# A change to a kernel

A Trainium2 kernel in raw Bass. Each change is traced through the code before it is run; then its result is given, and at the end why.

## The inputs

From the reference program:

~~~python
kernel_name = 'mk_metaformer_d2_conv_nhwc512_r4_b62b75'
~~~

The reference program's inputs, by name, type and shape:

~~~text
x: float32 [2, 16, 64, 128]
L0_conv_pos_bias: float32 [8, 64, 7]
L0_conv_W_qkv: float32 [128, 384]
L0_conv_W_out: float32 [128, 128]
L0_ffn_gate_w: float32 [8, 128]
L0_ffn_gate_b: float32 [8]
L0_ffn_sw1: float32 [2, 512, 128]
L0_ffn_sb1: float32 [2, 512]
L0_ffn_sw2: float32 [2, 128, 512]
L0_ffn_sb2: float32 [2, 128]
L0_ffn_rw1: float32 [8, 512, 128]
L0_ffn_rb1: float32 [8, 512]
L0_ffn_rw2: float32 [8, 128, 512]
L0_ffn_rb2: float32 [8, 128]
L1_conv_mask: float32 [1, 16, 1, 64, 64]
L1_conv_Wq: float32 [128, 128]
L1_conv_bq: float32 [128]
L1_conv_Wk: float32 [128, 128]
L1_conv_bk: float32 [128]
L1_conv_Wv: float32 [128, 128]
L1_conv_bv: float32 [128]
L1_conv_Wp: float32 [128, 128]
L1_conv_bp: float32 [128]
L1_conv_pos_bias: float32 [8, 64, 64]
L1_ffn_gate_w: float32 [8, 128]
L1_ffn_base_w1: float32 [8, 256, 128]
L1_ffn_spline_w1: float32 [8, 256, 128, 8]
L1_ffn_scaler_w1: float32 [8, 256, 128]
L1_ffn_base_w2: float32 [8, 256, 128]
L1_ffn_spline_w2: float32 [8, 256, 128, 8]
L1_ffn_scaler_w2: float32 [8, 256, 128]
L1_ffn_base_w3: float32 [8, 128, 256]
L1_ffn_spline_w3: float32 [8, 128, 256, 8]
L1_ffn_scaler_w3: float32 [8, 128, 256]
~~~

## The kernel

This version passes the check below. Parts that the changes do not touch are left out, as marked.

~~~python
from contextlib import ExitStack
import concourse.bass as bass
import numpy as np
from concourse import mybir
F32 = mybir.dt.float32
U32 = mybir.dt.uint32
F32R = mybir.dt.float32r
I32 = mybir.dt.int32
ACT = mybir.ActivationFunctionType
ALU = mybir.AluOpType
X = mybir.AxisListType.X
P = 128
TOKENS = 2048
TILES = TOKENS // P
GROUP = 4
TURNS = TILES // GROUP
HEADS = 8
DK = 16
PAIRS = HEADS // 2
BLK = 64
NEIGH = 3
FAR = -1.0e30
WINDOWS = 16
EXPERTS = 8
# ... lines 25 to 39 left out
SLOT_TILES = CHOICES * TOKENS // P + EXPERTS - 1
SPARE = P
PAIRED = CHOICES * TILES
KNOTS_PER_UNIT = 2.5
# ... lines 44 to 47 left out
C_ID = 0
C_HEAD = C_ID + P
C_HALF = C_HEAD + HEADS
C_UPPER = C_HALF + 2
# ... lines 52 to 58 left out
C_END = C_SPARE + 1
class Count:
    def __init__(self, sem, per_turn, credit=0):
        self.sem, self.per_turn, self.credit = sem, per_turn, credit
    def give_credit(self, eng):
        eng.sem_inc(self.sem, self.credit)
    def wait(self, eng, turn, n):
        eng.wait_ge(self.sem, turn * self.per_turn + (self.credit + n))
class TileCount:
    def __init__(self, sem, times=1, unroll=2, before=2):
        self.sem, self.times, self.unroll = sem, times, unroll
        self.credit = before * times
    def give_credit(self, eng):
        eng.sem_inc(self.sem, self.credit)
    def wait(self, eng, turn, n, part=None):
        done = self.times if part is None else part + 1
        eng.wait_ge(self.sem, turn * (self.unroll * self.times) + (n * self.times + done + self.credit))
class Chain:
    def __init__(self, eng, sem, turn=0, per_turn=0, done=0):
        self.eng, self.sem, self.turn, self.per_turn, self.done = eng, sem, turn, per_turn, done
    def after(self, ins):
        ins.then_inc(self.sem, 1)
        self.done += 1
        self.eng.wait_ge(self.sem, self.turn * self.per_turn + self.done if self.per_turn else self.done)
def layer_norm_stats(sb, sem, tag, x_sb, eps, stats=None, arrivals=None):
    taken = stats is not None
    if not taken:
        stats = sb(f"{tag}_stats", [P, TILES, 6])
    moments = sb(f"{tag}_moments", [P, TILES, 2])
    dev = sb(f"{tag}_dev", [P, TILES])
    rstd = sb(f"{tag}_rstd", [P, TILES])
    s_stats, s_mom, s_dev, s_rstd = (sem(f"{tag}_{n}") for n in ("s_stats", "s_mom", "s_dev", "s_rstd"))
    def vector(eng):
        if not taken:
            for t in range(TILES):
                if arrivals is not None and t % GROUP == 0:
                    eng.wait_ge(arrivals[t // GROUP], 16)
                eng.bn_stats(stats[:, t, :], x_sb[:, t, :]).then_inc(s_stats, 1)
        for t in range(TILES):
            if not taken:
                eng.wait_ge(s_stats, t + 1)
            eng.bn_aggr(moments[:, t, :], stats[:, t, :]).then_inc(s_mom, 1)
        eng.wait_ge(s_mom, TILES)
        eng.tensor_scalar(dev[:, :], moments[:, :, 1], eps, None, ALU.add).then_inc(s_mom, 1)
        eng.wait_ge(s_dev, 1)
        eng.reciprocal(rstd[:, :], dev[:, :]).then_inc(s_rstd, 1)
        eng.wait_ge(s_rstd, 1)
    def scalar(eng):
        eng.preload_act_table(ACT.Sqrt)
        eng.wait_ge(s_mom, TILES + 1)
        eng.activation(dev[:, :], dev[:, :], ACT.Sqrt).then_inc(s_dev, 1)
# ... lines 110 to 120 stand in the diff
            return own.enter_context(nc.sbuf_tensor(f"{tag}_{name}", shape, dt))
        def two(name, shape):
            return [sb(f"{name}{i}", shape) for i in range(2)]
        def ps(name, shape):
            return own.enter_context(nc.psum_tensor(f"{tag}_{name}", shape, F32))
# ... lines 126 to 422 stand in the diff
    level = sb(f"{tag}_level", shape)
    rank = sb(f"{tag}_rank", [P, TILES, EXPERTS])
    other = scores.unsqueeze(2).to_broadcast(shape)
    own = scores.unsqueeze(3).to_broadcast(shape)
    first = earlier.rearrange("p (a b) -> p a b", b=EXPERTS).unsqueeze(1).to_broadcast(shape)
    eng.tensor_tensor(above[:, :, :, :], other, own, ALU.is_gt)
    chain.after(eng.tensor_tensor(level[:, :, :, :], other, own, ALU.is_equal))
    chain.after(eng.tensor_tensor(level[:, :, :, :], level[:, :, :, :], first, ALU.mult))
    chain.after(eng.tensor_tensor(above[:, :, :, :], above[:, :, :, :], level[:, :, :, :], ALU.add))
    chain.after(eng.tensor_reduce(rank[:, :, :], above[:, :, :, :], X, ALU.add))
    return rank
def gelu_experts(nc, ctx, x_sb, consts, d, pool_work, to_clear, stats):
    ident = consts[:, C_ID:C_ID + P]
    with ExitStack() as own:
        def sb(name, shape, dt=F32):
            return own.enter_context(nc.sbuf_tensor(f"f0_{name}", shape, dt))
        def ps(name, shape):
            return own.enter_context(nc.psum_tensor(f"f0_{name}", shape, F32))
        def sem(name):
            return ctx.enter_context(nc.semaphore(f"f0_{name}"))
        ALL = EXPERTS + SHARED
        moments, rstd, stats_vector, stats_scalar = layer_norm_stats(sb, sem, "ln", x_sb, 1e-5, stats)
        xn = sb("xn", [P, TILES, P])
# ... lines 446 to 448 left out
        probs = sb("probs", [P, TILES, EXPERTS])
        top = sb("top", [P, TILES])
        mix = sb("mix", [P, TILES, ALL])
# ... lines 452 to 457 left out
        ps_up = [ps(f"ps_up{i}", [P, GROUP * P]) for i in range(4)]
        ps_dn = [ps(f"ps_dn{i}", [P, GROUP, P]) for i in range(2)]
        ps_free = [ps(f"ps_free{i}", [P, GROUP, P]) for i in range(2)]
# ... lines 461 to 464 left out
        STEPS = 2 * TURNS
# ... lines 466 to 469 left out
        normed = sem("normed")
        turned = sem("turned")
# ... lines 472 to 475 left out
        mixed = sem("mixed")
# ... lines 477 to 483 left out
        measured = sem("measured")
# ... lines 485 to 487 left out
        added = Count(sem("added"), STEPS * GROUP, credit=2 * GROUP)
        cols = Count(sem("cols"), 2)
# ... lines 490 to 492 left out
        with nc.Block() as block:
# ... lines 494 to 505 left out
            def _(eng):
# ... lines 507 to 509 left out
                for g in range(TURNS + 1):
                    if g >= 1:
                        eng.wait_ge(turned_out, g)
                    if g < TURNS:
                        for t in range(GROUP):
                            eng.wait_ge(normed, g * GROUP + t + 1)
                            mm = eng.transpose(ps_t[:, t, :], xn[:, g * GROUP + t, :], ident)
                        mm.then_inc(turned, 1)
                    if g >= 1:
                        for t in range((g - 1) * GROUP, g * GROUP):
                            mm = eng.matmul(ps_g[:, t, :], nT[:, t, :], gate[:, 0:EXPERTS], start=True, stop=True)
                mm.then_inc(gated, 1)
                def turn_mix(g):
                    eng.wait_ge(mixed, 1)
                    if g >= 1:
                        eng.wait_ge(mixT_out, g)
                    for t in range(GROUP):
                        mm = eng.transpose(ps_t[0:ALL, t, :], mix[:, g * GROUP + t, :], ident)
                    mm.then_inc(mixT_mm, 1)
                def output_biases(g):
# ... lines 530 to 532 left out
                    for t in range(GROUP):
                        mm = eng.matmul(ps_free[g % 2][:, t, :], mixT[:, g * GROUP + t, :], b2[:, :],
                                        start=True, stop=True)
                    mm.then_inc(b2_mm, 1)
                def go_up(i, s):
# ... lines 538 to 540 left out
                    for c in range(CH0):
                        acted.wait(eng, i, s * CH0 + c + 1 - 4)
                        for j, (wj, nj) in enumerate(PARTS):
                            mm = eng.matmul(ps_up[c][:, :], w_parts[a][wj][:, c * P:(c + 1) * P],
                                            n_parts[nj][:, g * GROUP:(g + 1) * GROUP, :],
                                            start=(j == 0), stop=(j == len(PARTS) - 1))
                        mm.then_inc(up.sem, 1)
                def go_down(i, s):
                    a, g = divmod(s, TURNS)
                    acted.wait(eng, i, (s + 1) * CH0)
                    added.wait(eng, i, (s - 1) * GROUP)
                    for t in range(GROUP):
                        for c in range(CH0):
                            mm = eng.matmul(ps_dn[s % 2][:, t, :], hid[s % 2][:, c, t * P:(t + 1) * P],
                                            wt[a][:, FF0 + c * P:FF0 + (c + 1) * P],
                                            start=(c == 0), stop=(c == CH0 - 1))
                    mm.then_inc(down.sem, 1)
# ... lines 558 to 573 left out
            def _(eng):
                down.give_credit(eng)
                stats_scalar(eng)
                for g in range(TURNS):
                    eng.wait_ge(turned, g + 1)
# ... lines 579 to 581 left out
                eng.activation(probs[:, :, :], probs[:, :, :], ACT.Exp).then_inc(s_exp, 1)
                eng.preload_act_table(ACT.Gelu)
                def pair_of_experts(i):
                    for s in range(STEPS):
                        a = s // TURNS
                        down.wait(eng, i, s - 1)
                        for c in range(CH0):
                            up.wait(eng, i, s * CH0 + c + 1)
                            eng.activation(hid[s % 2][:, c, :], ps_up[c][:, :], ACT.Gelu,
                                           bias=wt[a][:, 2 * FF0 + c:2 * FF0 + c + 1]).then_inc(acted.sem, 1)
# ... lines 592 to 604 left out
            def _(eng):
                stats_vector(eng)
                for t in range(TILES):
                    eng.tensor_scalar(xn[:, t, :], x_sb[:, t, :], moments[:, t, 0:1], rstd[:, t:t + 1],
                                      ALU.subtract, ALU.mult).then_inc(normed, 1)
# ... lines 610 to 654 left out
                def measure(s):
                    added.wait(eng, HALF - 1, (s + 1) * GROUP)
                    for t in range((s - TURNS) * GROUP, (s - TURNS + 1) * GROUP):
                        eng.bn_stats(stats[:, t, :], x_sb[:, t, :]).then_inc(measured, 1)
# ... lines 659 to 692 left out
    def work(eng):
        eng.dma_start(pos1[:, :, :], d["pos1"]).then_inc(s_tab, 16)
        eng.dma_start(mask1[:, :, :], d["mask1"]).then_inc(s_tab, 16)
        eng.wait_ge(s_tab, 32)
        shape = [P, PAIRS, 2, BLK]
        for n in range(WINDOWS // 2):
            eng.tensor_tensor(window_bias[:, n, :, :].rearrange("p (h b) k -> p h b k", b=2),
                              pos1[:, :, :].unsqueeze(2).to_broadcast(shape),
                              mask1[:, 2 * n:2 * n + 2, :].unsqueeze(1).to_broadcast(shape), ALU.add)\
               .then_inc(s_added, 1)
        with eng.Fori(0, EXPERTS // 2) as i:
            for a in range(2):
                at = bass.ds(2 * i + a, 1)
                eng.dma_start(raw[a][:, :], d["experts1"][at, :, :]).then_inc(loaded[a].sem, 16)
                eng.dma_start(scal[a][:, :], d["scalers1"][at, :, :]).then_inc(loaded[a].sem, 16)
            for a in range(2):
                loaded[a].wait(eng, i, 32)
                eng.sem_inc(gate, 1)
                first = raw[a][:, 0:BASES * 2 * FF1].rearrange("p (c o) -> p c o", c=BASES)
                eng.tensor_tensor(first, first, scal[a][:, 0:SCAL12].unsqueeze(1)
                                  .to_broadcast([P, BASES, 2 * FF1]), ALU.mult).then_inc(scaled.sem, 1)
                last = raw[a][:, W12:].rearrange("p (k c o) -> p k c o", k=CH1, c=FEAT)
                eng.tensor_tensor(last[:, :, 0:BASES, :], last[:, :, 0:BASES, :],
                                  scal[a][:, SCAL12:].rearrange("p (k o) -> p k o", k=CH1)
                                  .unsqueeze(2).to_broadcast([P, CH1, BASES, P]), ALU.mult)\
                   .then_inc(scaled.sem, 1)
                scaled.wait(eng, i, 2 * a + 1)
                eng.tensor_tensor(first[:, 0:FOLDS, :], first[:, 0:FOLDS, :], first[:, FOLDS:, :], ALU.subtract)\
                   .then_inc(prepared.sem, 1)
                scaled.wait(eng, i, 2 * a + 2)
                for k in range(CH1):
                    eng.tensor_tensor(last[:, k, 0:FOLDS, :], last[:, k, 0:FOLDS, :], last[:, k, FOLDS:BASES, :],
                                      ALU.subtract).then_inc(prepared.sem, 1)
                prepared.wait(eng, i, 3 * a + 3)
                rows = bass.ds((2 * i + a) * P, P)
                eng.dma_start(w12_dram[rows, :], raw[a][:, 0:W12]).then_inc(stored[a].sem, 16)
                eng.dma_start(w3_dram[rows, :], raw[a][:, W12:]).then_inc(stored[a].sem, 16)
            for a in range(2):
                stored[a].wait(eng, i, 32)
        eng.wait_ge(s_added, WINDOWS // 2)
# ... lines 733 to 736 left out
def route(nc, ctx, x_sb, consts, d, normed_dram, out, slots, lots, stats):
    ident = consts[:, C_ID:C_ID + P]
    with ExitStack() as own:
        def sb(name, shape, dt=F32):
            return own.enter_context(nc.sbuf_tensor(f"rt_{name}", shape, dt))
        def ps(name, shape):
            return own.enter_context(nc.psum_tensor(f"rt_{name}", shape, F32))
        def sem(name):
            return ctx.enter_context(nc.semaphore(f"rt_{name}"))
        moments, rstd, stats_vector, stats_scalar = layer_norm_stats(sb, sem, "ln", x_sb, 1e-5, stats)
        wide = [P, TILES, EXPERTS]
        xn = sb("xn", [P, TILES, P])
# ... lines 749 to 756 left out
        total = sb("total", wide)
# ... lines 758 to 760 left out
        before = sb("before", [P, EXPERTS, EXPERTS])
# ... lines 762 to 781 left out
        normed = sem("normed")
        turned = sem("turned")
# ... lines 784 to 935 left out
    def wait(self, eng, turn, n):
        eng.wait_ge(self.sems[n % 2], turn * 16 + (16 * (n // 2 + 1) + self.credit))
def spline_experts(nc, ctx, consts, ident, normed_dram, out, w12_dram, w3_dram, slots, lots):
    with ExitStack() as own:
        def sb(name, shape, dt=F32):
            return own.enter_context(nc.sbuf_tensor(f"kan_{name}", shape, dt))
        def ps(name, shape):
            return own.enter_context(nc.psum_tensor(f"kan_{name}", shape, F32))
        def sem(name):
            return ctx.enter_context(nc.semaphore(f"kan_{name}"))
# ... lines 946 to 948 left out
        def count(name, times=1):
# ... lines 950 to 977 left out
        px.turned = count("xturned")
        ps_x = [ps(f"ps_x{i}", [P, P]) for i in range(2)]
# ... lines 980 to 993 left out
        LAST = SLOT_TILES - 1
# ... lines 995 to 1009 left out
        with nc.Block() as block:
# ... lines 1011 to 1042 left out
                def step(turn, n):
                    fetch12(turn, n + 2)
                    if exists(turn, n - 2):
                        fetch3(turn, n)
# ... lines 1047 to 1051 left out
                def turn_x(turn, n):
                    if exists(turn, n):
                        in_x.wait(eng, turn, n)
                        px.copied.wait(eng, turn, n - 2)
                        eng.transpose(ps_x[n % 2][:, :], slot_x[n % 2][:, :], ident).then_inc(px.turned.sem, 1)
# ... lines 1057 to 1088 left out
                def step(turn, n):
                    layer3(turn, n - 2)
                    turn_x(turn, n + 3)
                    layers12(turn, n + 1)
# ... lines 1093 to 1096 left out
            def _(eng):
# ... lines 1098 to 1109 left out
                def distances(part, turn, n):
                    part.spread.wait(eng, turn, n)
                    t = part.t[n % 2][:, :, :]
                    eng.activation(t, t, ACT.Abs, bias=minus_reach).then_inc(part.dist.sem, 1)
                def squares(part, turn, n):
                    part.inside.wait(eng, turn, n)
                    part.summed.wait(eng, turn, n - 1)
# ... lines 1117 to 1124 left out
                def x_spread(turn, n):
                    if exists(turn, n):
                        px.turned.wait(eng, turn, n)
                        px.ready.wait(eng, turn, n - 2)
                        eng.activation(px.u[n % 2][:, :], ps_x[n % 2][:, :], ACT.Copy).then_inc(px.copied.sem, 1)
# ... lines 1130 to 1139 left out
                def half(turn, n):
                    px.used.wait(eng, turn, n)
                    ph.copied.wait(eng, turn, n - 1)
                    eng.activation(h1[:, :], ps_h[n % 2][:, 0:CH1, :], ACT.Copy).then_inc(h1_ok.sem, 1)
# ... lines 1144 to 1157 left out
                def step(turn, n):
                    half(turn, n)
                    x_squares(turn, n + 2)
                    x_silu(turn, n + 2)
                    x_spread(turn, n + 3)
                    x_distances(turn, n + 3)
                    store(turn, n - 2)
                    spread(ph, turn, n)
                    distances(ph, turn, n)
                    silu(ph, turn, n)
                    squares(ph, turn, n)
# ... lines 1169 to 1172 left out
            def _(eng):
# ... lines 1174 to 1179 left out
                def inside(part, turn, n):
                    part.dist.wait(eng, turn, n)
                    t = part.t[n % 2][:, :, :]
                    eng.tensor_scalar(t, t, REACH, REACH, ALU.min, ALU.subtract).then_inc(part.inside.sem, 1)
                def bases(part, turn, n):
# ... lines 1185 to 1187 left out
                    eng.scalar_tensor_tensor(near, t, 1.0, near, ALU.add, ALU.mult).then_inc(part.cubed.sem, 1)
                    part.used.wait(eng, turn, n - 2)
                    part.cubed.wait(eng, turn, n)
                    eng.scalar_tensor_tensor(part.f[n % 2][:, FOLDS:, :], near, 0.0, far, ALU.min, ALU.subtract)\
                       .then_inc(part.summed.sem, 1)
                    part.summed.wait(eng, turn, n)
                    for j in range(FOLDS):
                        ins = eng.scalar_tensor_tensor(part.f[n % 2][:, j, :], part.u[n % 2][:, :],
                                                       (FIRST_MIDDLE + j) / KNOTS_PER_UNIT,
                                                       part.f[n % 2][:, FOLDS + j, :], ALU.is_lt, ALU.mult)
                    ins.then_inc(part.ready.sem, 1)
# ... lines 1199 to 1217 left out
                def step(turn, n):
                    product(turn, n)
                    x_bases(turn, n + 2)
                    x_inside(turn, n + 3)
                    inside(ph, turn, n)
                    bases(ph, turn, n)
                tiles(eng, step)
            @block.gpsimd
            def _(eng):
                for c in (tokens_ok, slots_ok, out_y):
                    c.give_credit(eng)
                def gather_x(turn, n):
                    if exists(turn, n):
                        px.turned.wait(eng, turn, n - 2)
# ... lines 1232 to 1236 left out
                        eng.indirect_dma_start(out=slot_x[n % 2][:, :], out_offset=None, in_=normed_dram,
                                               in_offset=bass.IndirectOffsetOnAxis(ap=tokens_x[n % 2][:, 0:1], axis=0))\
                           .then_inc(in_x.of(n), 16)
                def slots_of(turn, n):
                    if exists(turn, n):
                        eng.tensor_copy(slots_y[n % 2][:, :].unsqueeze(1), slots[:, bass.ds(2 * turn + n, 1), :])\
# ... lines 1243 to 1247 left out
                def scatter_y(turn, n):
                    if exists(turn, n):
# ... lines 1250 to 1252 left out
                        eng.indirect_dma_start(
                            out=out, out_offset=bass.IndirectOffsetOnAxis(ap=slots_y[n % 2][:, 0:1], axis=0),
                            in_=y_sb[n % 2][:, :], in_offset=None, compute_op=ALU.add).then_inc(scattered.sem, 16)
                for n in range(4):
                    gather_x(0, n)
                def step(turn, n):
                    landed_y(turn, n - 3)
                    slots_of(turn, n - 1)
                    gather_x(turn, n + 4)
                    scatter_y(turn, n - 2)
                tiles(eng, step)
# ... lines 1264 to 1268 left out
def build(nc, d, out, stop=9):
    with ExitStack() as ctx:
        def sb(name, shape, dt=F32):
            return ctx.enter_context(nc.sbuf_tensor(name, shape, dt))
        def sem(name):
            return ctx.enter_context(nc.semaphore(name))
        x_sb = sb("x_sb", [P, TILES, P])
        consts = sb("consts", [P, C_END])
        ident = consts[:, C_ID:C_ID + P]
# ... lines 1278 to 1287 left out
        with ExitStack() as own:
            bias0 = own.enter_context(nc.sbuf_tensor("bias0", [P, HEADS, BLK], F32))
            pads0 = own.enter_context(nc.sbuf_tensor("pads0", [P, HEADS, 2 * NEIGH], F32))
            filled = sem("filled")
            def load0(eng):
                for g in range(TURNS):
                    at = slice(g * GROUP, (g + 1) * GROUP)
                    eng.dma_start(x_sb[:, at, :], d["x"].rearrange("(t p) c -> p t c", p=P)[:, at, :])\
                       .then_inc(s_x[g], 16)
                eng.dma_start(consts[:, :], d["consts"]).then_inc(s_c, 16)
                eng.dma_start(w0_sb[:, :], d["w0"]).then_inc(s_w0, 16)
                eng.dma_start(bias0[:, :, :], d["bias0"]).then_inc(s_w0, 16)
                eng.dma_start(pads0[:, :, :], d["pads0"]).then_inc(s_w0, 16)
            def arrived0(eng):
                eng.wait_ge(s_c, 16)
                eng.wait_ge(s_w0, 48)
            def fill0(eng, logits):
                for lg in logits:
# ... lines 1306 to 1312 stand in the diff
        w3_dram = nc.dram_tensor("w3_dram", (EXPERTS * P, W3), F32).ap()
        normed_dram = nc.dram_tensor("normed_dram", (TOKENS + SPARE, P), F32).ap()
        window_bias = sb("window_bias", [P, WINDOWS // 2, HEADS, BLK])
        slots = sb("slots", [P, SLOT_TILES, 2], U32)
        lots = sb("lots", [P, SLOT_TILES], U32)
        with ExitStack() as own:
            work = spline_weights(nc, lambda name, shape: own.enter_context(nc.sbuf_tensor(f"sw_{name}", shape, F32)),
                                  lambda name: sem(f"sw_{name}"), d, w12_dram, w3_dram, window_bias)
# ... lines 1321 to 1340 stand in the diff
def constants():
    c = np.zeros((P, C_END), np.float32)
    lane = np.arange(P)
    c[:, C_ID:C_ID + P] = np.eye(P)
    c[lane, C_HEAD + lane // DK] = DK ** -0.5
    c[lane, C_HALF + lane // DK % 2] = 1.0
    c[:, C_UPPER:C_UPPER + P] = lane[:, None] < lane[None, :]
    c[:, C_ONES:C_ONES + P] = 1.0
    e = np.arange(EXPERTS)
    c[:, C_EARLIER:C_TILE] = (e[None, :] < e[:, None]).reshape(1, -1)
# ... lines 1351 to 1356 left out
def layouts(i):
    a = {k: np.asarray(v) for k, v in i.items()}
    f = np.float32
    d = {"x": a["x"].reshape(TOKENS, P), "consts": constants()}
    wqkv = a["L0_conv_W_qkv"]
    d["w0"] = np.concatenate([wqkv, a["L0_conv_W_out"]], 1)
    keys = np.full((HEADS, BLK, BLK + 2 * NEIGH), FAR, f)
    for s in range(BLK):
        keys[:, s, s:s + 2 * NEIGH + 1] = a["L0_conv_pos_bias"][:, s, :]
    rows = keys.reshape(PAIRS, 2 * BLK, -1).transpose(1, 0, 2)
    rows = np.repeat(rows, 2, 1)
    d["bias0"] = rows[:, :, NEIGH:NEIGH + BLK]
    d["pads0"] = np.concatenate([rows[:, :, :NEIGH], rows[:, :, NEIGH + BLK:]], 2)
# ... lines 1370 to 1381 left out
    d["rows1"] = np.tile(np.concatenate([a["L1_conv_bv"], a["L1_conv_bp"]]), (P, 1))
    d["pos1"] = a["L1_conv_pos_bias"].reshape(PAIRS, P, BLK).transpose(1, 0, 2)
    mask = a["L1_conv_mask"].reshape(WINDOWS, BLK, BLK).transpose(1, 0, 2)
# ... lines 1385 to 1395 left out
def kernel(**inputs):
    import concourse.bacc as bacc
    from concourse.bass_utils import run_bass_kernel_spmd as run
# ... lines 1399 to 1404 left out
    r = run(nc, [{f"in_{n}": a for n, a in arrays.items()}], core_ids=[0])
    return r.results[0]["out"][:TOKENS].reshape(2, 16, 64, P)
~~~

## The check

Each version is built for the chip and then run in the instruction-level simulator with its race detector on. The run must end, and the outputs must be finite and agree with the reference within bounds. A version can fail by a data race, a semaphore race, a deadlock, NaN or inf, wrong values, a read of memory that it has not written, or a refusal by the build. The simulator fills memory that was never written with NaN and refuses most reads of bytes that still belong to an earlier tile.

## Change 1, to the kernel above

~~~diff
--- before.py
+++ after.py
@@ -110,11 +110,8 @@
     return moments, rstd, vector, scalar
 def attention(nc, sem, tag, x_sb, consts, load, arrived, keys, bias_of, fill, w, eps, next_stats,
               x_stats=None, x_arrivals=None):
-    LAG = 4
-    V_BUFFERS = LAG
+    V_BUFFERS = 4
     ident = consts[:, C_ID:C_ID + P]
-    head_scales = consts[:, C_HEAD:C_HEAD + HEADS]
-    half_of = [consts[:, C_HALF + i:C_HALF + i + 1] for i in range(2)]
     bq, bk, bv, bp = w.get("bq"), w.get("bk"), w.get("bv"), w.get("bp")
     with ExitStack() as own:
         def sb(name, shape, dt=F32):
@@ -126,297 +123,266 @@
         moments, rstd, stats_vector, stats_scalar = layer_norm_stats(sb, sem, "ln", x_sb, eps, x_stats, x_arrivals)
         xn = two("xn", [P, P])
         xnT = two("xnT", [P, P])
-        qT = two("qT", [P, P])
         kT = two("kT", [P, P])
-        v = [sb(f"v{i}", [P, P]) for i in range(V_BUFFERS)]
-        q_heads = two("q_heads", [P, 2, HEADS, BLK])
+        v = [sb(f"v{i}", [P, 2, P]) for i in range(V_BUFFERS)]
+        q_heads = two("q_heads", [P, 2, 2, BLK])
         logits = two("logits", [P, HEADS, keys])
         probs = two("probs", [P, HEADS, keys])
         weights = two("weights", [P, HEADS, BLK])
         probsT = two("probsT", [P, PAIRS, P])
-        top = two("top", [P, HEADS])
+        below = two("below", [P, HEADS])
         total = two("total", [P, HEADS])
         zT = two("zT", [P, P])
-        ps_x = ps("ps_x", [P, P])
-        ps_out = ps("ps_out", [P, 1, P])
+        q_scale = sb("q_scale", [P, 2])
+        q_bias = sb("q_bias", [P, 2])
+        ps_S = ps("ps_S", [P, PAIRS, 2, 2 * P])
+        ps_Z = ps("ps_Z", [P, 2, GROUP, P])
+        ps_P = ps("ps_P", [P, PAIRS, P])
         ps_qkv = ps("ps_qkv", [P, 3, P])
-        ps_S = [ps(f"ps_S{i}", [P, HEADS, BLK]) for i in range(2)]
-        ps_P = ps("ps_P", [P, PAIRS, P])
-        ps_Z = [ps(f"ps_Z{b}", [P, P]) for b in range(2)]
-        def tile_count(name):
-            return TileCount(sem(name), unroll=LAG, before=LAG)
-        normed = tile_count("normed")
-        turned = tile_count("turned")
-        xnT_ok = tile_count("xnT_ok")
-        proj = tile_count("proj")
-        q_ok = tile_count("q_ok")
-        k_ok = tile_count("k_ok")
-        v_copied = tile_count("v_copied")
-        v_ok = tile_count("v_ok") if bv is not None else v_copied
-        heads_ok = tile_count("heads_ok")
-        scored = tile_count("scored")
-        biased = tile_count("biased")
-        topped = tile_count("topped")
-        shifted = tile_count("shifted")
-        exped = tile_count("exped")
-        summed = tile_count("summed")
-        inv = tile_count("inv")
-        norm_p = tile_count("norm_p")
-        probs_turned = tile_count("probs_turned")
-        probsT_ok = tile_count("probsT_ok")
-        mixed = tile_count("mixed")
-        z_half = tile_count("z_half")
-        z_ok = tile_count("z_ok")
-        out_done = tile_count("out_done")
-        based = tile_count("based")
-        added = tile_count("added")
-        measured = TileCount(sem("measured"), unroll=LAG, before=0)
+        ps_x = ps_Z[:, 0, 2, :]
+        ps_out = ps_Z[:, 1, 2, :]
+        normed = sem("normed")
+        turned = sem("turned")
+        xnT_ok = sem("xnT_ok")
+        proj = sem("proj")
+        q_ready = sem("q_ready")
+        q_ok = sem("q_ok")
+        k_ok = sem("k_ok")
+        zeroed = sem("zeroed")
+        v_ok = sem("v_ok")
+        scored = sem("scored")
+        biased = sem("biased")
+        topped = sem("topped")
+        exped = sem("exped")
+        inv = sem("inv")
+        norm_p = sem("norm_p")
+        probs_turned = sem("probs_turned")
+        probsT_ok = sem("probsT_ok")
+        mixed = sem("mixed")
+        z_ok = sem("z_ok")
+        out_done = sem("out_done")
+        based = sem("based")
+        added = sem("added")
+        measured = sem("measured")
         gate = sem("gate")
-        assert TILES % LAG == 0
-        def steps(eng, step):
-            for n in range(LAG):
-                step(0, n)
-            with eng.Fori(0, TILES // LAG - 1) as i:
-                for n in range(LAG, 2 * LAG):
-                    step(i, n)
-            for n in range(LAG, 2 * LAG):
-                step(TILES // LAG - 1, n)
+        LAST = 7
         def stage(work):
-            def run(turn, n):
-                if not isinstance(turn, int) or 0 <= LAG * turn + n < TILES:
-                    work(turn, n)
+            def run(n):
+                if 0 <= n < TILES:
+                    work(n)
             return run
-        def tile(turn, n):
-            return bass.ds(LAG * turn + n, 1)
+        def after(eng, count, n):
+            if n >= 0:
+                eng.wait_ge(count, n + 1)
         with nc.Block() as block:
             @block.sync
             def _(eng):
                 load(eng)
             @block.tensor
             def _(eng):
-                for c in (xnT_ok, q_ok, k_ok, v_copied, biased, probsT_ok, z_ok, added):
-                    c.give_credit(eng)
                 arrived(eng)
                 @stage
-                def turn_x(turn, n):
-                    normed.wait(eng, turn, n)
-                    xnT_ok.wait(eng, turn, n - 1)
-                    eng.transpose(ps_x[:, :], xn[n % 2][:, :], ident).then_inc(turned.sem, 1)
-                @stage
-                def project(turn, n):
-                    xnT_ok.wait(eng, turn, n)
-                    for c in (q_ok, k_ok, v_copied):
-                        c.wait(eng, turn, n - 1)
+                def turn_x(n):
+                    after(eng, normed, n)
+                    after(eng, xnT_ok, n - 1)
+                    eng.transpose(ps_x, xn[n % 2][:, :], ident).then_inc(turned, 1)
+                @stage
+                def project(n):
+                    after(eng, xnT_ok, n)
+                    for c in (q_ok, k_ok, v_ok):
+                        after(eng, c, n - 1)
                     x, to = xnT[n % 2][:, :], ps_qkv
                     eng.matmul(to[:, 0, :], w["wq"], x, start=True, stop=True)
                     eng.matmul(to[:, 1, :], w["wk"], x, start=True, stop=True)
-                    eng.matmul(to[:, 2, :], x, w["wv"], start=True, stop=True).then_inc(proj.sem, 1)
-                @stage
-                def score(turn, n):
-                    heads_ok.wait(eng, turn, n)
-                    k_ok.wait(eng, turn, n)
-                    biased.wait(eng, turn, n - 2)
-                    for hp in range(PAIRS):
-                        for b in range(2):
-                            mm = eng.matmul(ps_S[n % 2][:, 2 * hp + b, :],
-                                            q_heads[n % 2][:, b, 2 * hp:2 * hp + 2, :],
-                                            kT[n % 2][:, b * BLK:(b + 1) * BLK], start=True, stop=True)
-                    mm.then_inc(scored.sem, 1)
-                @stage
-                def turn_probs(turn, n):
-                    norm_p.wait(eng, turn, n)
-                    probsT_ok.wait(eng, turn, n - 1)
+                    eng.matmul(to[:, 2, :], x, w["wv"], start=True, stop=True).then_inc(proj, 1)
+                @stage
+                def score(n):
+                    after(eng, q_ok, n)
+                    after(eng, k_ok, n)
+                    after(eng, biased, n - 2)
+                    for b in range(2):
+                        for hp in range(PAIRS):
+                            rows = slice(2 * DK * hp, 2 * DK * (hp + 1))
+                            mm = eng.matmul(ps_S[:, hp, n % 2, b * BLK:(b + 1) * BLK],
+                                            q_heads[n % 2][rows, b, :, :],
+                                            kT[n % 2][rows, b * BLK:(b + 1) * BLK], start=True, stop=True)
+                    mm.then_inc(scored, 1)
+                @stage
+                def turn_probs(n):
+                    after(eng, norm_p, n)
+                    after(eng, probsT_ok, n - 1)
                     for hp in range(PAIRS):
                         mm = eng.transpose(ps_P[:, hp, :], weights[n % 2][:, 2 * hp:2 * hp + 2, :], ident)
-                    mm.then_inc(probs_turned.sem, 1)
-                @stage
-                def mix(turn, n):
-                    probsT_ok.wait(eng, turn, n)
-                    v_ok.wait(eng, turn, n)
-                    z_ok.wait(eng, turn, n - 1)
+                    mm.then_inc(probs_turned, 1)
+                @stage
+                def mix(n):
+                    after(eng, probsT_ok, n)
+                    after(eng, v_ok, n)
+                    after(eng, z_ok, n - 2)
                     eng.sem_inc(gate, 1)
                     for hp in range(PAIRS):
                         cols = slice(2 * DK * hp, 2 * DK * (hp + 1))
                         for b in range(2):
                             rows = slice(b * BLK, (b + 1) * BLK)
-                            mm = eng.matmul(ps_Z[b][cols, :], v[n % V_BUFFERS][rows, cols],
-                                            probsT[n % 2][rows, hp, :], start=True, stop=True)
-                    mm.then_inc(mixed.sem, 1)
-                @stage
-                def project_out(turn, n):
-                    z_ok.wait(eng, turn, n)
-                    added.wait(eng, turn, n - 1)
-                    eng.matmul(ps_out[:, 0, :], zT[n % 2][:, :], w["wo"], start=True, stop=True)\
-                       .then_inc(out_done.sem, 1)
-                def step(turn, n):
-                    project(turn, n - 1)
-                    mix(turn, n - 4)
-                    score(turn, n - 2)
-                    turn_x(turn, n)
-                    project_out(turn, n - 4)
-                    turn_probs(turn, n - 3)
-                steps(eng, step)
+                            for r in range(2):
+                                mm = eng.matmul(ps_Z[cols, b, n % 2, 0:BLK], v[n % V_BUFFERS][rows, r, cols],
+                                                probsT[n % 2][rows, hp, r * BLK:(r + 1) * BLK],
+                                                start=(r == 0), stop=(r == 1))
+                    mm.then_inc(mixed, 1)
+                @stage
+                def project_out(n):
+                    after(eng, z_ok, n)
+                    after(eng, added, n - 1)
+                    eng.matmul(ps_out, zT[n % 2][:, :], w["wo"], start=True, stop=True).then_inc(out_done, 1)
+                for i in range(TILES + LAST):
+                    turn_x(i)
+                    mix(i - 4)
+                    score(i - 1)
+                    turn_probs(i - 3)
+                    project(i)
+                    project_out(i - 4)
             @block.scalar
             def _(eng):
-                for c in (turned, proj, heads_ok, scored, mixed, probs_turned, shifted):
-                    c.give_credit(eng)
                 stats_scalar(eng)
                 arrived(eng)
                 eng.preload_act_table(ACT.Exp)
-                @stage
-                def copy_x(turn, n):
-                    turned.wait(eng, turn, n)
-                    proj.wait(eng, turn, n - 2)
-                    eng.activation(xnT[n % 2][:, :], ps_x[:, :], ACT.Copy).then_inc(xnT_ok.sem, 1)
-                @stage
-                def copy_qkv(turn, n):
-                    proj.wait(eng, turn, n)
-                    heads_ok.wait(eng, turn, n - 2)
-                    if bq is not None:
-                        eng.activation(qT[n % 2][:, :], ps_qkv[:, 0, :], ACT.Identity, bias=bq)\
-                           .then_inc(q_ok.sem, 1)
+                eng.wait_ge(q_ready, 1)
+                @stage
+                def copy_x(n):
+                    after(eng, turned, n)
+                    after(eng, proj, n - 2)
+                    eng.activation(xnT[n % 2][:, :], ps_x, ACT.Copy).then_inc(xnT_ok, 1)
+                @stage
+                def scale_q(n):
+                    after(eng, proj, n)
+                    after(eng, scored, n - 2)
+                    for r in range(2):
+                        q = ps_qkv[:, 0, :].rearrange("p (b i) -> p b i", b=2)
+                        if bq is not None:
+                            ins = eng.activation(q_heads[n % 2][:, :, r, :], q, ACT.Identity, scale=q_scale[:, r:r + 1],
+                                                 bias=q_bias[:, r:r + 1])
+                        else:
+                            ins = eng.activation(q_heads[n % 2][:, :, r, :], q, ACT.Copy, scale=q_scale[:, r:r + 1])
+                    ins.then_inc(q_ok, 1)
+                @stage
+                def copy_k(n):
+                    after(eng, proj, n)
+                    after(eng, scored, n - 2)
+                    if bk is not None:
+                        eng.activation(kT[n % 2][:, :], ps_qkv[:, 1, :], ACT.Identity, bias=bk).then_inc(k_ok, 1)
                     else:
-                        eng.activation(qT[n % 2][:, :], ps_qkv[:, 0, :], ACT.Copy).then_inc(q_ok.sem, 1)
-                    scored.wait(eng, turn, n - 2)
-                    if bk is not None:
-                        eng.activation(kT[n % 2][:, :], ps_qkv[:, 1, :], ACT.Identity, bias=bk)\
-                           .then_inc(k_ok.sem, 1)
-                    else:
-                        eng.activation(kT[n % 2][:, :], ps_qkv[:, 1, :], ACT.Copy).then_inc(k_ok.sem, 1)
-                    mixed.wait(eng, turn, n - V_BUFFERS)
-                    eng.activation(v[n % V_BUFFERS][:, :], ps_qkv[:, 2, :], ACT.Copy).then_inc(v_copied.sem, 1)
-                @stage
-                def exponentials(turn, n):
-                    shifted.wait(eng, turn, n)
-                    eng.activation(probs[n % 2][:, :, :], probs[n % 2][:, :, :], ACT.Exp).then_inc(exped.sem, 1)
-                @stage
-                def copy_probs(turn, n):
-                    probs_turned.wait(eng, turn, n)
-                    mixed.wait(eng, turn, n - 2)
-                    eng.activation(probsT[n % 2][:, :, :], ps_P[:, :, :], ACT.Copy).then_inc(probsT_ok.sem, 1)
-                def step(turn, n):
-                    copy_qkv(turn, n - 1)
-                    copy_x(turn, n)
-                    copy_probs(turn, n - 3)
-                    exponentials(turn, n - 2)
-                steps(eng, step)
+                        eng.activation(kT[n % 2][:, :], ps_qkv[:, 1, :], ACT.Copy).then_inc(k_ok, 1)
+                @stage
+                def copy_v(n):
+                    if n == 0:
+                        eng.wait_ge(zeroed, V_BUFFERS)
+                    after(eng, proj, n)
+                    after(eng, mixed, n - V_BUFFERS)
+                    for r in range(2):
+                        heads = "p (h r c) -> p h r c"
+                        ins = eng.activation(v[n % V_BUFFERS][:, r, :].rearrange(heads, r=2, c=DK)[:, :, r, :],
+                                             ps_qkv[:, 2, :].rearrange(heads, r=2, c=DK)[:, :, r, :], ACT.Copy)
+                    ins.then_inc(v_ok, 1)
+                @stage
+                def exponentials(n):
+                    after(eng, topped, n)
+                    after(eng, norm_p, n - 2)
+                    for h in range(HEADS):
+                        ins = eng.activation(probs[n % 2][:, h, :], logits[n % 2][:, h, :], ACT.Exp,
+                                             bias=below[n % 2][:, h:h + 1], accum_out=total[n % 2][:, h:h + 1])
+                    ins.then_inc(exped, 1)
+                @stage
+                def copy_probs(n):
+                    after(eng, probs_turned, n)
+                    after(eng, mixed, n - 2)
+                    eng.activation(probsT[n % 2][:, :, :], ps_P[:, :, :], ACT.Copy).then_inc(probsT_ok, 1)
+                for i in range(TILES + LAST):
+                    scale_q(i - 1)
+                    copy_v(i - 1)
+                    copy_x(i)
+                    exponentials(i - 2)
+                    copy_probs(i - 3)
+                    copy_k(i)
             @block.gpsimd
             def _(eng):
-                if bv is not None:
-                    v_ok.give_credit(eng)
+                for b in range(V_BUFFERS):
+                    eng.memset(v[b][:, :, :], 0.0).then_inc(zeroed, 1)
                 arrived(eng)
                 @stage
-                def spread_heads(turn, n):
-                    q_ok.wait(eng, turn, n)
-                    scored.wait(eng, turn, n - 2)
-                    shape = [P, 2, HEADS, BLK]
-                    eng.tensor_tensor(q_heads[n % 2][:, :, :, :],
-                                      qT[n % 2][:, :].rearrange("p (b i) -> p b i", b=2).unsqueeze(2).to_broadcast(shape),
-                                      head_scales.unsqueeze(1).unsqueeze(3).to_broadcast(shape), ALU.mult)\
-                       .then_inc(heads_ok.sem, 1)
-                @stage
-                def normalise(turn, n):
-                    inv.wait(eng, turn, n)
-                    probs_turned.wait(eng, turn, n - 2)
+                def normalise(n):
+                    after(eng, inv, n)
+                    after(eng, probs_turned, n - 2)
                     eng.tensor_tensor(weights[n % 2][:, :, :], probs[n % 2][:, :, 0:BLK],
                                       total[n % 2][:, :].unsqueeze(2).to_broadcast([P, HEADS, BLK]), ALU.mult)\
-                       .then_inc(norm_p.sem, 1)
-                @stage
-                def add_bv(turn, n):
-                    v_copied.wait(eng, turn, n)
-                    eng.tensor_tensor(v[n % V_BUFFERS][:, :], v[n % V_BUFFERS][:, :], bv, ALU.add).then_inc(v_ok.sem, 1)
-                @stage
-                def add_bp(turn, n):
-                    normed.wait(eng, turn, n)
+                       .then_inc(norm_p, 1)
+                @stage
+                def add_bp(n):
+                    after(eng, normed, n)
                     eng.sem_inc(gate, 1)
-                    eng.tensor_tensor(x_sb[:, tile(turn, n), :], x_sb[:, tile(turn, n), :], bp.unsqueeze(1), ALU.add)\
-                       .then_inc(based.sem, 1)
-                def step(turn, n):
-                    normalise(turn, n - 3)
-                    spread_heads(turn, n - 1)
-                    if bv is not None:
-                        add_bv(turn, n - 1)
+                    eng.tensor_tensor(x_sb[:, n, :], x_sb[:, n, :], bp, ALU.add).then_inc(based, 1)
+                for i in range(TILES + LAST):
                     if bp is not None:
-                        add_bp(turn, n)
-                steps(eng, step)
+                        add_bp(i)
+                    normalise(i - 3)
             @block.vector
             def _(eng):
-                for c in (normed, topped, summed, exped, inv, norm_p, out_done, z_half, based):
-                    c.give_credit(eng)
                 stats_vector(eng)
                 arrived(eng)
                 fill(eng, logits)
-                @stage
-                def norm(turn, n):
-                    turned.wait(eng, turn, n - 2)
-                    at = tile(turn, n)
-                    eng.tensor_scalar(xn[n % 2][:, :], x_sb[:, at, :], moments[:, at, 0], rstd[:, at],
-                                      ALU.subtract, ALU.mult).then_inc(normed.sem, 1)
-                @stage
-                def add_bias(turn, n):
-                    scored.wait(eng, turn, n)
-                    shifted.wait(eng, turn, n - 2)
-                    eng.tensor_tensor(logits[n % 2][:, :, 0:BLK], ps_S[n % 2][:, :, :], bias_of(turn, n), ALU.add)\
-                       .then_inc(biased.sem, 1)
-                @stage
-                def shift(turn, n):
-                    biased.wait(eng, turn, n)
-                    eng.tensor_reduce(top[n % 2][:, :], logits[n % 2][:, :, :], X, ALU.max).then_inc(topped.sem, 1)
-                    topped.wait(eng, turn, n)
-                    norm_p.wait(eng, turn, n - 2)
-                    eng.tensor_tensor(probs[n % 2][:, :, :], logits[n % 2][:, :, :],
-                                      top[n % 2][:, :].unsqueeze(2).to_broadcast([P, HEADS, keys]), ALU.subtract)\
-                       .then_inc(shifted.sem, 1)
-                @stage
-                def row_sums(turn, n):
-                    exped.wait(eng, turn, n)
-                    eng.tensor_reduce(total[n % 2][:, :], probs[n % 2][:, :, :], X, ALU.add).then_inc(summed.sem, 1)
-                @stage
-                def invert_sums(turn, n):
-                    summed.wait(eng, turn, n)
-                    eng.reciprocal(total[n % 2][:, :], total[n % 2][:, :]).then_inc(inv.sem, 1)
-                def z_block(n, b):
-                    return zT[n % 2][:, b * BLK:(b + 1) * BLK]
-                @stage
-                def first_heads(turn, n):
-                    mixed.wait(eng, turn, n)
-                    out_done.wait(eng, turn, n - 2)
-                    for b in range(2):
-                        ins = eng.tensor_scalar(z_block(n, b), ps_Z[b][:, 0:BLK], half_of[0], None, ALU.mult)
-                    ins.then_inc(z_half.sem, 1)
-                @stage
-                def second_heads(turn, n):
-                    z_half.wait(eng, turn, n)
-                    for b in range(2):
-                        ins = eng.scalar_tensor_tensor(z_block(n, b), ps_Z[b][:, BLK:], half_of[1], z_block(n, b),
-                                                       ALU.mult, ALU.add)
-                    ins.then_inc(z_ok.sem, 1)
-                @stage
-                def add_out(turn, n):
-                    out_done.wait(eng, turn, n)
+                half = consts[:, C_HALF:C_HALF + 2]
+                if bq is not None:
+                    eng.tensor_scalar(q_bias[:, :], half, bq, DK ** -0.5, ALU.mult, ALU.mult)
+                eng.tensor_scalar(q_scale[:, :], half, DK ** -0.5, None, ALU.mult).then_inc(q_ready, 1)
+                @stage
+                def norm(n):
+                    after(eng, turned, n - 2)
+                    eng.tensor_scalar(xn[n % 2][:, :], x_sb[:, n, :], moments[:, n, 0:1], rstd[:, n:n + 1],
+                                      ALU.subtract, ALU.mult).then_inc(normed, 1)
+                @stage
+                def add_bias(n):
+                    after(eng, scored, n)
+                    after(eng, exped, n - 2)
+                    eng.tensor_tensor(logits[n % 2][:, :, 0:BLK].rearrange("p (h b) k -> p h b k", b=2),
+                                      ps_S[:, :, n % 2, 0:P].rearrange("p h (b k) -> p h b k", b=2),
+                                      bias_of(n).rearrange("p (h b) k -> p h b k", b=2), ALU.add).then_inc(biased, 1)
+                @stage
+                def take_max(n):
+                    after(eng, biased, n)
+                    eng.tensor_reduce(below[n % 2][:, :], logits[n % 2][:, :, :], X, ALU.max, negate=True)\
+                       .then_inc(topped, 1)
+                @stage
+                def invert_sums(n):
+                    after(eng, exped, n)
+                    eng.reciprocal(total[n % 2][:, :], total[n % 2][:, :]).then_inc(inv, 1)
+                @stage
+                def take_z(n):
+                    after(eng, mixed, n)
+                    after(eng, out_done, n - 2)
+                    z = zT[n % 2][:, :].rearrange("p (b i) -> p b i", b=2)
+                    if bv is not None:
+                        eng.tensor_scalar(z, ps_Z[:, :, n % 2, 0:BLK], bv, None, ALU.add).then_inc(z_ok, 1)
+                    else:
+                        eng.tensor_copy(z, ps_Z[:, :, n % 2, 0:BLK]).then_inc(z_ok, 1)
+                @stage
+                def add_out(n):
+                    after(eng, out_done, n)
                     if bp is not None:
-                        based.wait(eng, turn, n)
-                    at = tile(turn, n)
-                    eng.tensor_tensor(x_sb[:, at, :], x_sb[:, at, :], ps_out[:, :, :], ALU.add)\
-                       .then_inc(added.sem, 1)
-                @stage
-                def measure(turn, n):
-                    added.wait(eng, turn, n)
+                        after(eng, based, n)
+                    eng.tensor_tensor(x_sb[:, n, :], x_sb[:, n, :], ps_out, ALU.add).then_inc(added, 1)
+                @stage
+                def measure(n):
+                    after(eng, added, n)
                     eng.sem_inc(gate, 1)
-                    at = tile(turn, n)
-                    eng.bn_stats(next_stats[:, at, :], x_sb[:, at, :]).then_inc(measured.sem, 1)
-                def step(turn, n):
-                    norm(turn, n)
-                    row_sums(turn, n - 3)
-                    first_heads(turn, n - 4)
-                    invert_sums(turn, n - 3)
-                    second_heads(turn, n - 4)
-                    add_bias(turn, n - 2)
-                    add_out(turn, n - 4)
-                    shift(turn, n - 2)
-                    measure(turn, n - 4)
-                steps(eng, step)
-                measured.wait(eng, TILES // LAG - 1, LAG - 1)
+                    eng.bn_stats(next_stats[:, n, :], x_sb[:, n, :]).then_inc(measured, 1)
+                for i in range(TILES + LAST):
+                    norm(i)
+                    add_bias(i - 2)
+                    invert_sums(i - 3)
+                    take_max(i - 2)
+                    measure(i - 7)
+                    add_out(i - 5)
+                    take_z(i - 4)
+                eng.wait_ge(measured, TILES)
 def rank_experts(eng, chain, sb, scores, earlier, tag):
     shape = [P, TILES, EXPERTS, EXPERTS]
     above = sb(f"{tag}_above", shape)
@@ -1306,7 +1272,7 @@
                     eng.tensor_copy(lg[:, :, BLK:BLK + 2 * NEIGH], pads0[:, :, :]).then_inc(filled, 1)
                 eng.wait_ge(filled, 2)
             attention(nc, attention_sem, "a0", x_sb, consts, load0, arrived0, BLK + 2 * NEIGH,
-                      lambda turn, n: bias0[:, :, :], fill0,
+                      lambda n: bias0[:, :, :], fill0,
                       {n: w0_sb[:, i * P:(i + 1) * P] for i, n in enumerate(("wq", "wk", "wv", "wo"))}, 1e-6, stats,
                       x_arrivals=s_x)
         w12_dram = nc.dram_tensor("w12_dram", (EXPERTS * P, W12), F32).ap()
@@ -1321,20 +1287,22 @@
             gelu_experts(nc, ctx, x_sb, consts, d, work, attention_sems.values(), stats)
         with ExitStack() as own:
             w1_sb = own.enter_context(nc.sbuf_tensor("w1_sb", [P, 4 * P + 2], F32))
-            rows1 = own.enter_context(nc.sbuf_tensor("rows1", [P, 2 * P], F32))
+            bp_row = own.enter_context(nc.sbuf_tensor("bp_row", [P, P], F32))
+            bv_col = own.enter_context(nc.sbuf_tensor("bv_col", [P, 1], F32))
             s_w1 = sem("s_w1")
             def load1(eng):
                 eng.dma_start(w1_sb[:, :], d["w1"]).then_inc(s_w1, 16)
-                eng.dma_start(rows1[:, :], d["rows1"]).then_inc(s_w1, 16)
+                eng.dma_start(bp_row[:, :], d["rows1"][:, P:]).then_inc(s_w1, 16)
+                eng.dma_start(bv_col[:, :], d["rows1"][0:1, 0:P].rearrange("o p -> p o")).then_inc(s_w1, 16)
             def arrived1(eng):
-                eng.wait_ge(s_w1, 32)
+                eng.wait_ge(s_w1, 48)
             def fill1(eng, logits):
                 pass
             w = {n: w1_sb[:, i * P:(i + 1) * P] for i, n in enumerate(("wq", "wk", "wv", "wo"))}
             w |= {"bq": w1_sb[:, 4 * P:4 * P + 1], "bk": w1_sb[:, 4 * P + 1:4 * P + 2],
-                  "bv": rows1[:, 0:P], "bp": rows1[:, P:]}
+                  "bv": bv_col[:, :], "bp": bp_row[:, :]}
             attention(nc, attention_sem, "a1", x_sb, consts, load1, arrived1, BLK,
-                      lambda turn, n: window_bias[:, bass.ds((turn * GROUP + n) % (WINDOWS // 2), 1), :, :],
+                      lambda n: window_bias[:, n % (WINDOWS // 2), :, :],
                       fill1, w, 1e-6, stats, stats)
         route(nc, ctx, x_sb, consts, d, normed_dram, out, slots, lots, stats)
         spline_experts(nc, ctx, consts, ident, normed_dram, out, w12_dram, w3_dram, slots, lots)
~~~

### Trace

Step 1. The diff, in order.
- Constants: `LAG` and the names `head_scales` and `half_of` go; `V_BUFFERS` stays 4.
- SBUF: `qT` and `top` go. `v` becomes [P,2,P], `q_heads` [P,2,2,BLK]; `below`, `q_scale` and `q_bias` are new.
- PSUM: `ps_S` is [P,4,2,256], `ps_Z` [P,2,4,128]; `ps_x` and `ps_out` become views in `ps_Z`; `ps_P` and `ps_qkv` stay.
- Semaphores: credited `TileCount`s become plain ones, waited through `after`.
- Tensor: unrolled loop of 23 steps, new order, row-sliced score, two accumulating matmuls per mix block.
- Scalar: scaled q copies, split v copies, Exp with bias and `accum_out`.
- GpSimd: memsets of `v`; `spread_heads` and `add_bv` removed.
- Vector: q scales, negated max, `take_z`, reordered loop.
- `build`: one-argument bias lambdas, `bp_row`, `bv_col`, `s_w1` to 48.

Step 2. Does PSUM fit? `ps_S` is 4*2*256*4 = 8192 B, four banks; `ps_Z` is 2*4*128*4 = 4096 B, two; `ps_P` and `ps_qkv` (1536 B, padded) take one each. The total is eight. SBUF shrinks: `q_heads` falls from 4096 to 1024 B per buffer, and `v` gains 512 B in each of four.

Step 3. Is the algebra kept? `q_scale[:, r]` keeps only rows whose head parity is r, so 32 rows of pair hp give score rows r*64+i. The output column block b goes to logits head index 2hp+b, which matches the repeated `bias0` rows. The transpose gives `probsT` rows (b,k) and columns (r,i). `v[:, r]` is zero outside parity r, so r=0 and r=1 add disjoint channels, and `start=(r == 0)` is followed at once by r=1 in the same bank and quadrant. The values agree. Moving `bv` behind the mixing is sound because normalised weights sum to one in a1, where `keys` is BLK; its `zT` partitions are channels, matching `bv_col`.

Step 4. Is every new buffer written first? The memsets raise `zeroed` to 4; `copy_v(0)` waits for 4, and Tensor waits on `v_ok`. Scalar waits `q_ready`, incremented by the Vector instruction after the `q_bias` one. `total` comes from `accum_out`, and `exped` is on the last of eight instructions. `s_w1` gets three DMAs, 48, and `arrived1` waits 48.

Step 5. Can the loops deadlock? Take step 10. Tensor: `turn_x(10)` needs norm(10); `mix(6)` needs probsT(6), Scalar step 9; `score(9)` needs q(9), Scalar step 10's head, and k(9), Scalar step 9. `turn_probs(7)` needs norm_p(7), whose `invert_sums(7)` needs exped(7), Scalar step 9. `project(10)` needs xnT(10), Scalar's third item. Scalar then does exponentials(8) after Vector's `take_max(8)`, which needs scored(8) from Tensor step 9; copy_probs(7); copy_k(10) after proj(10). Vector's `take_z(6)` needs mixed(6), and `add_out(5)` needs out_done(5) from Tensor step 9. No cycle. At step 0 the negative stages return. At step 22 `measure(15)` makes 16, which the final wait asks for.

Step 6. SBUF reuse: `logits` for n waits exped(n-2); `below` is overwritten after that; `probs` and `total` wait norm_p(n-2); `weights` waits probs_turned(n-2); `kT` and `q_heads` wait scored(n-2); `v` waits mixed(n-4); `zT` waits out_done(n-2). In a1, `add_bp(n)` waits normed(n) and `add_out(n)` waits based(n). All are ordered by address.

Step 7. Do row-sliced matmuls share a bank? Pair hp uses rows 32hp and writes bank hp of `ps_S`, one bank per row tile. In mix, rows b*64 go to bank b. Different row tiles of one mode stay apart, which the Trainium skill's PSUM page demands.

Step 8. Does another engine use those banks at the same time? One hp of `ps_S` is 2*256*4 = 2048 B, exactly a bank, so both parities n % 2 lie in one bank: parity 0 at bytes 0-511 and parity 1 at 1024-1535. `score(n)` writes it after `after(eng, biased, n - 2)`. `add_bias(n-1)` reads the other parity of all four banks after scored(n-1). For n=5, score(5) runs in Tensor step 6 and needs q_ok(5), k_ok(5), biased(3), plus normed(6) earlier in the step. Vector step 6 is norm(6), then add_bias(4). So normed(6) is raised before add_bias(4) begins, and nothing makes score(5) wait for biased(4). Scalar's q(5) needs proj(5) and scored(3), and its earlier exponentials reach only topped(3). The pair is unordered on four banks, in all quadrants.

Step 9. Does the same hold in `ps_Z`? `ps_x` is in bank 0 and `ps_out` in bank 1. `turn_x(6)` raises turned, and Scalar's copy_x(6) reads bank 0. Tensor goes on with `mix(2)`, writing `ps_Z[cols, 0, 0, 0:BLK]` in bank 0; it waits probsT_ok(2), v_ok(2) and z_ok(0), none of which is xnT_ok(6). A second unordered pair. A third: `add_out(1)` reads bank 1 after out_done(1), while `mix(2)` writes bank 1 without waiting for added(1). `take_z` and copy_x may also both read bank 0. By contrast `project_out(2)` waits z_ok(2), so it stays clear of take_z(2).

Step 10. Could distinct columns excuse this? The Trainium skill's PSUM page says the hazard is per bank and quadrant, disjoint columns included, and raises `PSUM_COLLISION`. The removed code had `ps_S0`, `ps_S1`, `ps_x`, `ps_out` and each `ps_Z` block as separate tensors, each a bank.

Step 11. Operand legality: Vector takes one PSUM input in `add_bias` and `add_out`; GpSimd touches only SBUF. Row tile 96 is a listed position. `scale` as a [P,1] operand with Copy and `negate=True` on the reduce rest on builder rules not printed.

Step 12. Weighing. Values, counts and addresses hold; no deadlock appears. The unordered same-bank accesses of steps 8 and 9 recur in nearly every tile, first copy_x against mix and add_bias against score. The forecast is a PSUM bank conflict reported as a data race. The remaining doubt is whether the detector judges by bank or only by bytes; by bytes alone the version would pass.

Verdict before the run: it fails with a data race (chance of passing: 42 in 100).

### Result

The version failed with a data race.

~~~text
PsumBankConflict: PSUM bank conflict (core 0): PE WRITE(a0_ps_S) and the earlier DVE READ(a0_ps_S) both use PSUM bank 0, partitions 0-31, and nothing orders them: the earlier instruction is DVE instruction #41 and engine PE is only synchronized with DVE instructions through #40.
Prior Instruction I-1406 : DVE TensorTensor wait:S[att_scored]>=1 out=[dt.float32@a0_logits0_set:[[560, 128], [70, 8], [1, 64]]] in=[dt.float32@a0_ps_S_set:[[2048, 128], [512, 4], [1, 128]], dt.float32@bias0_set:[[512, 128], [1, 512]]] op=AluOpType.add  update:S[att_biased]++1
Current Instruction I-95 :  PE Matmult wait:S[att_k_ok]>=2 out=[dt.float32@a0_ps_S_set+256:[[2048, 128], [1, 64]]] in=[dt.float32@a0_kT1_set:[[128, 32], [1, 64]], dt.float32@a0_q_heads1_set:[[256, 32], [1, 128]]] start_tensor_calc=True stop_tensor_calc=True tile_size=(32, 128) tile_position=(0, 0) 
~~~

## Trying a fix

Step 8 found it: the PE write at a0_ps_S+256, a0_q_heads1 and k_ok>=2 is score(1); DVE #41 is add_bias(0), and `after(eng, biased, n - 2)` leaves them unordered. Step 9's bank sharing in `ps_Z` is the same slip and is mended too.

~~~diff
--- before.py
+++ after.py
@@ -139,6 +139,6 @@
         ps_Z = ps("ps_Z", [P, 2, GROUP, P])
         ps_P = ps("ps_P", [P, PAIRS, P])
-        ps_qkv = ps("ps_qkv", [P, 3, P])
-        ps_x = ps_Z[:, 0, 2, :]
+        ps_qkv = ps("ps_qkv", [P, 4, P])
+        ps_x = ps_qkv[:, 3, :]
         ps_out = ps_Z[:, 1, 2, :]
         normed = sem("normed")
@@ -186,4 +186,6 @@
                     after(eng, normed, n)
                     after(eng, xnT_ok, n - 1)
+                    for c in (q_ok, k_ok, v_ok):
+                        after(eng, c, n - 1)
                     eng.transpose(ps_x, xn[n % 2][:, :], ident).then_inc(turned, 1)
                 @stage
@@ -200,5 +202,5 @@
                     after(eng, q_ok, n)
                     after(eng, k_ok, n)
-                    after(eng, biased, n - 2)
+                    after(eng, biased, n - 1)
                     for b in range(2):
                         for hp in range(PAIRS):
@@ -219,5 +221,5 @@
                     after(eng, probsT_ok, n)
                     after(eng, v_ok, n)
-                    after(eng, z_ok, n - 2)
+                    after(eng, added, n - 1)
                     eng.sem_inc(gate, 1)
                     for hp in range(PAIRS):
~~~

Scores wait for the preceding bias read. `ps_x` fills the last 512 B of the `ps_qkv` bank, used only by Tensor and Scalar, and `turn_x` waits for their copies. `mix` waits for `added`, which follows the preceding `take_z`. PSUM stays at eight banks. Each new wait at loop step i needs only earlier items of that step or step i-1, so no cycle appears. Faults in a1 or unprinted builder rules remain the main risk. Chance of passing: 84 in 100.

The patched version passed the check.

The pass confirms that the patched program is ordered in the simulator, in both attention layers; it was not run on a chip. The patch cures the fault. It gives up the overlap of `score(n)` with `add_bias(n-1)`, of `mix(n)` with `add_out(n-1)` and of `turn_x(n)` with the q, k and v copies of n-1. The second slot of `ps_S` no longer buys overlap. The `ps_x` and `mix` hunks were not tested alone.

## Why change 1 failed

Two engines on one PSUM bank and quadrant must be ordered, even where their columns are disjoint. The Trainium skill's PSUM page gives that rule.

Before the change the same n-2 wait was enough, because `ps_S[n % 2]` chose between two tensors of 2048 B, hence two banks.

A chip would be harmed whenever the two accesses overlap: the page measured a TensorE write against a VectorE read raising `PSUM_COLLISION`, with readers mostly getting wrong data.

The trace in hindsight. The forecast before the run was right. Step 8 decided it, with the same pair at a later tile: `score(5)` and `add_bias(4)`.

Step 12 is false in "first copy_x against mix": `mix(0)` comes in Tensor step 4, after `score(1)` in step 2, and the message names score against add_bias.

Its doubt whether the detector judges by bank is settled: it reported a conflict although the columns are disjoint. Step 11's doubt about `scale` and `negate=True` is settled by the patched version, which keeps both and was built and run with values that agree.

Step 9's further conflicts were never reported, since the failing run stopped at the first one. The patched version lacks them: `ps_x` has left `ps_Z`, and `mix` waits for `added` n-1.

To carry over. When double-buffered PSUM tensors are merged into one, compute the bytes per slot; if both slots fall in one 2 KiB bank and touch a common quadrant, a wait on the n-2 reader on another engine no longer protects, and the write must be ordered after the n-1 read too. The same holds for any other tensor or view placed in that bank, as `ps_x` and `ps_out` were in `ps_Z`.
